# A change to a kernel

A Trainium2 kernel in raw Bass. Each change is traced through the code before it is run; then its result is given, and at the end why.

## The inputs

From the reference program:

~~~python
kernel_name = 'mk_adj_preln_d1_adj_r2_bc9330'
_drawn_inputs = setup_inputs
def setup_inputs(seed: int=0):
    np.random.seed(seed)
    _w = jnp.asarray
    def _rec_inputs():
        import jax
        import jax.numpy as jnp
        _gk = jax.random.key(seed)
        x = -0.0002928 + 1 * jax.random.normal(jax.random.fold_in(_gk, 1), (64, 128, 256), jnp.float32)
        _a = jax.random.bernoulli(jax.random.fold_in(_gk, 2), 0.125, (64, 128, 128))
        adj = _a.astype(jnp.int32)
        return (x, adj)
    x, adj = _rec_inputs()
    def _L0_gnn_setup():
        import jax, jax.numpy as jnp
        import numpy as np
        L = 3
        D = 256
        B, N = (8, 512)
        EPS = 1e-05
        def layernorm(x, gamma, beta):
            mu = jnp.mean(x, axis=-1, keepdims=True)
            var = jnp.var(x, axis=-1, keepdims=True)
            return (x - mu) * jax.lax.rsqrt(var + EPS) * gamma + beta
        key = jax.random.key(seed)
        ks = jax.random.split(key, 12)
        s = 1.0 / np.sqrt(D)
        node_features = jax.random.normal(ks[0], (B, N, D), dtype=jnp.float32)
        adjacency_matrix = jax.random.randint(ks[1], (B, N, N), 0, 2, dtype=jnp.int32)
        return {'node_features': node_features, 'adjacency_matrix': adjacency_matrix, 'attn_w': jax.random.normal(ks[2], (L, 2 * D), dtype=jnp.float32) * (1.0 / np.sqrt(2 * D)), 'attn_b': jax.random.normal(ks[3], (L,), dtype=jnp.float32) * 0.01, 'W1': jax.random.normal(ks[4], (L, D, 4 * D), dtype=jnp.float32) * s, 'b1': jnp.zeros((L, 4 * D), dtype=jnp.float32), 'W2': jax.random.normal(ks[5], (L, 4 * D, D), dtype=jnp.float32) * (1.0 / np.sqrt(4 * D)), 'b2': jnp.zeros((L, D), dtype=jnp.float32), 'g1': jnp.ones((L, D), dtype=jnp.float32), 'beta1': jnp.zeros((L, D), dtype=jnp.float32), 'g2': jnp.ones((L, D), dtype=jnp.float32), 'beta2': jnp.zeros((L, D), dtype=jnp.float32)}
    _L0_gnn_all = _L0_gnn_setup()
    _L0_gnn_in = {k: v for k, v in _L0_gnn_all.items() if k in ('attn_w', 'attn_b', 'W1', 'b1', 'W2', 'b2', 'g1', 'beta1', 'g2', 'beta2')}
    del _L0_gnn_all
    return {'x': x, 'adj': adj, 'L0_gnn_attn_w': _L0_gnn_in['attn_w'], 'L0_gnn_attn_b': _L0_gnn_in['attn_b'], 'L0_gnn_W1': _L0_gnn_in['W1'], 'L0_gnn_b1': _L0_gnn_in['b1'], 'L0_gnn_W2': _L0_gnn_in['W2'], 'L0_gnn_b2': _L0_gnn_in['b2'], 'L0_gnn_g1': _L0_gnn_in['g1'], 'L0_gnn_beta1': _L0_gnn_in['beta1'], 'L0_gnn_g2': _L0_gnn_in['g2'], 'L0_gnn_beta2': _L0_gnn_in['beta2']}
def setup_inputs(seed=0):
    import zlib
    import numpy as np
    out = dict(_drawn_inputs(seed))
    spreads = {'L0_gnn_b1': (0.0, 0.1),
     'L0_gnn_b2': (0.0, 0.1),
     'L0_gnn_g1': (1.0, 0.2),
     'L0_gnn_beta1': (0.0, 0.1),
     'L0_gnn_g2': (1.0, 0.2),
     'L0_gnn_beta2': (0.0, 0.1)}
    factors = {'L0_gnn_attn_b': 64.0}
    for name, (base, spread) in spreads.items():
        noise = np.random.default_rng([zlib.crc32(name.encode()), seed]).standard_normal(out[name].shape)
        drawn = base * np.exp(spread * noise) if base else spread * noise
        out[name] = jnp.asarray(drawn.astype(out[name].dtype))
    for name, factor in factors.items():
        out[name] = (out[name] * factor).astype(out[name].dtype)
    return out
~~~

## The kernel

This version passes the check below. Parts that the changes do not touch are left out, as marked.

~~~python
from contextlib import ExitStack
import concourse.bass as bass
from concourse import mybir
from concourse.alu_op_type import AluOpType as ALU
ACT = mybir.ActivationFunctionType
AX_X = mybir.AxisListType.X
F32 = mybir.dt.float32
# ... lines 8 to 13 stand in the diff
EPS = 1e-5
SLOPE = 0.2
BIG = 3.0e38
POOL_CHUNKS = (0, 7)
LAG = 2
def gnn_kernel(nc, x, adj, attn_w, attn_b, W1, b1, W2, b2, g1, beta1, g2, beta2, out):
    B, N, D = x.shape
    L, _, HID = W1.shape
    assert N == P and D % P == 0 and HID % P == 0 and B % GPI == 0
    ITEMS = B // GPI
    KD = D // P
    KH = HID // P
    BANKS = GPI * D // 512
    PER = GPI // BANKS
    STEPS = L * ITEMS
    assert KH == 8 and ITEMS % 2 == 0 and BANKS == 2 and KD == 2 and GPI * P == 512
    with ExitStack() as ctx:
        def sb(name, shape, dt=F32):
            return ctx.enter_context(nc.sbuf_tensor(name, shape, dt))
        def ps(name, shape):
            return ctx.enter_context(nc.psum_tensor(name, shape, F32))
# ... lines 35 to 41 stand in the diff
        W2hi = sb("W2hi", [P, KH, D], F32R)
        W2lo = sb("W2lo", [P, KH, D], F32R)
        W1raw = sb("W1raw", [P, KD, HID])
        W2raw = sb("W2raw", [P, KH, D])
        ab = sb("ab", [P, L])
        rows = sb("rows", [P, 2, 7, D])
        b1c = sb("b1c", [P, L, KH])
        g1c = sb("g1c", [P, L, KD])
        be1c = sb("be1c", [P, L, KD])
        ident = sb("ident", [P, P])
        xin = sb("xin", [P, GPI, D])
        adjin = sb("adjin", [P, GPI, P], I32)
        ssc = sb("ssc", [P, 2, GPI])
        t = sb("t", [P, P, GPI])
        e = sb("e", [P, GPI, P])
        eT = sb("eT", [P, GPI, P])
# ... lines 58 to 64 stand in the diff
        G = sb("G", [P, 2, TOK])
        Ghi = [sb(f"Ghi{b}", [P, TOK], F32R) for b in range(4)]
        Glo = [sb(f"Glo{b}", [P, TOK], F32R) for b in range(4)]
        junk = sb("junk", [P, 2, D], BF16)
        st0 = sb("st0", [P, GPI, 6])
        st1 = sb("st1", [P, GPI, 6])
        st2 = sb("st2", [P, GPI, 6])
        mv0 = sb("mv0", [P, GPI, 2])
        mv1 = sb("mv1", [P, GPI, 2])
        mv2 = sb("mv2", [P, GPI, 2])
        ve0 = sb("ve0", [P, GPI])
        ve1 = sb("ve1", [P, GPI])
        ve2 = sb("ve2", [P, GPI])
        rs0 = sb("rs0", [P, GPI])
# ... lines 79 to 82 left out
        nmr1 = sb("nmr1", [P, GPI])
# ... lines 84 to 86 left out
        U = ps("U", [P, 2, 512])
        F = ps("F", [P, 2, BANKS, 512])
        T = ps("T", [P, 2, 512])
# ... lines 90 to 93 left out
        cb_ready = sem("cb_ready")
# ... lines 95 to 101 left out
        w2_ready = sem("w2_ready")
        w1_hi = sem("w1_hi")
        w2_hi = sem("w2_hi")
        in_bn = sem("in_bn")
        in_mv = sem("in_mv")
        in_rs = sem("in_rs")
# ... lines 108 to 114 stand in the diff
        sj_stored = sem("sj_stored")
        sj_loaded = sem("sj_loaded")
        t_ready = sem("t_ready")
        max_steps = sem("max_steps")
        exp_done = sem("exp_done")
        et_ready = sem("et_ready")
# ... lines 121 to 124 left out
        bn1 = sem("bn1")
        mv1_done = sem("mv1_done")
        rs1_steps = sem("rs1_steps")
        n1_done = sem("n1_done")
        ht_psum = sem("ht_psum")
# ... lines 130 to 138 left out
        hres_steps = sem("hres_steps")
        x2_done = sem("x2_done")
# ... lines 141 to 150 left out
        G2, BE2, G1, CB, B2 = 2, 3, 4, 5, 6
        def row(l, j):
            return rows[:, l % 2, j, :]
        def row4(l, j):
            return rows[:, l % 2, j, :].unsqueeze(1).broadcast_to([P, GPI, D])
        sj_dram = nc.dram_tensor("sj_dram", [P, GPI], F32, kind="Internal").ap()
        def steps(engine, body):
            for l in range(L):
                head = 3 if l == 0 else 1
                tail = ITEMS - 5 if l == 0 else ITEMS - 3
# ... lines 161 to 165 left out
                for i in range(tail, ITEMS):
                    body(l, i, i % 2)
        def at(l, i, off):
            n = l * ITEMS + i + off
            if isinstance(n, int) and not 0 <= n < STEPS:
                return None
            return n
        def group(l, i, off):
            return (i + off) % ITEMS if isinstance(i, int) else i + off
        def layer(l, i, off):
            return (l * ITEMS + i + off) // ITEMS if isinstance(i, int) else l
        def input_group(l, i, off):
            return i + off if l == 0 and (not isinstance(i, int) or i + off < ITEMS) else None
        def last_of_layer(l, i):
            return isinstance(i, int) and i == ITEMS - 1 and l < L - 1
        def first_of_layer(l, i):
            return l > 0 and isinstance(i, int) and i == 0
        def after(engine, semaphore, value):
            if not isinstance(value, int) or value > 0:
                engine.wait_ge(semaphore, value)
# ... lines 186 to 192 left out
        def _(sp):
            def load(n):
                if not (isinstance(n, int) and n == 0):
                    sp.wait_ge(x0_done, GPI * n)
                    sp.wait_ge(mask_done, n)
# ... lines 198 to 200 left out
            def load_aw(l, done):
                sp.dma_start(rows[:, l % 2, 0:2, :].rearrange("p a d -> p (a d)"),
                             attn_w[l].partition_broadcast(P)).then_inc(done, 16)
            def load_rows(l, done):
                for j, src in ((G2, g2), (BE2, beta2), (G1, g1), (CB, beta1), (B2, b2)):
# ... lines 206 to 217 left out
            with sp.Fori(2, ITEMS) as n:
# ... lines 219 to 225 left out
            sp.wait_ge(x_done, GPI * ITEMS)
# ... lines 227 to 229 left out
            sp.wait_ge(x0_done, GPI * ITEMS)
            sp.dma_start(xin[:, :, :], x_g[0, :, :, :]).then_inc(s_xin, 16)
            with sp.Fori(0, ITEMS - 1) as g:
# ... lines 233 to 235 left out
            for q in range(0, GPI, 2):
                sp.wait_ge(x_done, GPI * (STEPS - 1) + q + 1)
                sp.dma_start(out_g[ITEMS - 1, :, q, :], xs[:, ITEMS - 1, q, :]).then_inc(s_out, 16)
            sp.wait_ge(s_out, 16 * (ITEMS - 1 + GPI))
        @block.gpsimd
        def _(pool):
            nc.gpsimd.memset(ident[:, :], 0.0).then_inc(s_id, 1)
# ... lines 243 to 246 left out
            nc.gpsimd.affine_select(out=ident[:, :], in_=ident[:, :], compare_op=ALU.not_equal, fill=1.0,
                                    base=0, pattern=[[-1, P]], channel_multiplier=1).then_inc(s_id, 1)
            def rstd(n, mv, mv_done, ve, rs, steps_sem):
                pool.wait_ge(mv_done, GPI * (n + 1))
                nc.gpsimd.tensor_tensor(ve[:, :], mv[:, :, 1], epsc[:, :], ALU.add).then_inc(steps_sem, 1)
                pool.wait_ge(steps_sem, 2 * n + 1)
                nc.gpsimd.tensor_tensor(rs[:, :], ve[:, :], mhalf[:, :], ALU.pow).then_inc(steps_sem, 1)
            def rstd1(n):
                pool.wait_ge(mv1_done, GPI * (n + 1))
                after(pool, n1_done, GPI * n)
                nc.gpsimd.tensor_tensor(ve1[:, :], mv1[:, :, 1], epsc[:, :], ALU.add).then_inc(rs1_steps, 1)
                nc.gpsimd.tensor_tensor(nm1[:, :], mv1[:, :, 0], mone[:, :], ALU.mult).then_inc(rs1_steps, 1)
# ... lines 259 to 261 left out
                nc.gpsimd.tensor_tensor(nmr1[:, :], nm1[:, :], rs1[:, :], ALU.mult).then_inc(rs1_steps, 1)
            def w1_lo(l, c0, c1):
                pool.wait_ge(w1_hi, KH * l + c1)
                cols = slice(c0 * P, c1 * P)
                nc.gpsimd.tensor_tensor(W1lo[:, :, cols], W1raw[:, :, cols], W1hi[:, :, cols].bitcast(F32),
                                        ALU.subtract).then_inc(w1_ready, c1 - c0)
            def w2_lo(l, c0, c1):
                pool.wait_ge(w2_hi, KH * l + c1)
                nc.gpsimd.tensor_tensor(W2lo[:, c0:c1, :], W2raw[:, c0:c1, :], W2hi[:, c0:c1, :].bitcast(F32),
                                        ALU.subtract).then_inc(w2_ready, c1 - c0)
            def split_h(n, p):
                after(pool, u_ready, KH * (n - 1))
                for k in range(KD):
                    pool.wait_ge(h_act, 2 * (KD * n + k) + 2)
# ... lines 276 to 281 left out
            rstd(0, mv0, in_mv, ve0, rs0, in_rs)
            w1_lo(0, 0, KH)
            rstd(1, mv0, in_mv, ve0, rs0, in_rs)
            w2_lo(0, 0, 3)
            rstd1(0)
            rstd(2, mv0, in_mv, ve0, rs0, in_rs)
            split_h(0, 0)
            w2_lo(0, 3, KH)
            rstd(3, mv0, in_mv, ve0, rs0, in_rs)
            def output(n, g):
                pool.wait_ge(x_done, GPI * (n + 1))
                pool.wait_ge(s_xin, 16 * (ITEMS + g + 1))
                nc.gpsimd.tensor_tensor(xs[:, g, :, :], xs[:, g, :, :], xin[:, :, :], ALU.add).then_inc(o_ready, 1)
            def body(l, i, p):
                nxt, prev = at(l, i, 1), at(l, i, -1)
                split_g(at(l, i, 0), 0)
                if nxt is not None:
# ... lines 299 to 308 stand in the diff
            steps(pool, body)
            for b in range(BANKS):
                two = slice(b * PER, (b + 1) * PER)
                pool.wait_ge(mv2_done, GPI * (STEPS - 1) + (b + 1) * PER)
                nc.gpsimd.tensor_tensor(ve2[:, two], mv2[:, two, 1], epsc[:, two], ALU.add).then_inc(rs2_steps, 1)
                pool.wait_ge(rs2_steps, 2 * (STEPS - 1) + 2 * b + 1)
                nc.gpsimd.tensor_tensor(rs2[:, two], ve2[:, two], mhalf[:, two], ALU.pow).then_inc(rs2_steps, 1)
        @block.scalar
        def _(act):
            def features(n):
                act.wait_ge(in_nmr, n + 1)
                for q in range(GPI):
# ... lines 321 to 332 stand in the diff
                nc.scalar.dma_start(sj_dram, sij[:, g, GPI:2 * GPI]).then_inc(sj_stored, 16)
            def load_sj(n):
                act.wait_ge(sj_stored, 16 * (n - 1))
                act.wait_ge(exp_done, GPI * n)
                nc.scalar.dma_start(t[:, :, :].rearrange("p j q -> p (j q)"),
                                    sj_dram.rearrange("j q -> (j q)").partition_broadcast(P)).then_inc(sj_loaded, 16)
            def copy_eT(n):
# ... lines 340 to 349 stand in the diff
                after(act, u_ready, KH * (n - 1))
                for k in range(KD):
                    act.wait_ge(ht_psum, KD * n + k + 1)
                    for dst in (hT, Hhi[p]):
                        nc.scalar.activation(dst[:, k, :], T[:, k, :], ACT.Identity, bias=be1c[:, l, k:k + 1],
                                             scale=g1c[:, l, k:k + 1]).then_inc(h_act, 1)
            def w1_hi_part(l, c0, c1):
                act.wait_ge(s_w1raw, 16 * (l + 1))
                if l:
                    act.wait_ge(u_ready, KH * (ITEMS * l - 1) + c1)
                cols = slice(c0 * P, c1 * P)
                nc.scalar.copy(W1hi[:, :, cols], W1raw[:, :, cols]).then_inc(w1_hi, c1 - c0)
            def w2_hi_part(l, c0, c1):
                act.wait_ge(s_w2raw, 16 * (l + 1))
                if l:
                    act.wait_ge(w2_done, KH * (ITEMS * l - 1) + c1)
                nc.scalar.copy(W2hi[:, c0:c1, :], W2raw[:, c0:c1, :]).then_inc(w2_hi, c1 - c0)
            def gelu(n, l, c):
# ... lines 368 to 370 left out
                    wait_glo(act, n, c - 2)
                elif not isinstance(n, int) or n > 0:
                    wait_glo(act, n - 1, KH + c - 2)
                nc.scalar.activation(G[:, c % 2, :], U[:, c % 2, :], ACT.Gelu, bias=b1c[:, l, c:c + 1]).then_inc(gelu_done, 1)
                after(act, w2_done, m - 3)
# ... lines 376 to 424 stand in the diff
            steps(act, body)
            for q in range(1, GPI, 2):
                act.wait_ge(x_done, GPI * (STEPS - 1) + q + 1)
                nc.scalar.dma_start(out_g[ITEMS - 1, :, q, :], xs[:, ITEMS - 1, q, :]).then_inc(s_out, 16)
        @block.vector
        def _(dve):
            dve.wait_ge(s_id, 5)
            def dots(m, g, l, qs=range(GPI)):
                if l:
                    dve.wait_ge(x_done, GPI * (m - ITEMS + 1))
                if l == 2:
                    dve.wait_ge(s_rows2, 16 * 6)
                for q in qs:
                    if l == 0:
                        dve.wait_ge(x0_done, GPI * m + q + 1)
                    for a in range(2):
                        k = 2 * q + a
                        if k >= 2:
                            dve.wait_ge(dots_done, 2 * GPI * m + k - 1)
                        nc.vector.scalar_tensor_tensor(
                            out=junk[:, k % 2, :], in0=xs[:, g, q, :], scalar=1.0, in1=row(l, a), op0=ALU.mult,
                            op1=ALU.mult, accum_out=sij[:, g, a * GPI + q:a * GPI + q + 1]).then_inc(dots_done, 1)
            def statistics0(n):
                dve.wait_ge(s_xin, 16 * (n + 1))
                for q in range(GPI):
                    nc.vector.bn_stats(st0[:, q, :], xin[:, q, :]).then_inc(in_bn, 1)
            def aggregate0(n):
                for q in range(GPI):
                    nc.vector.bn_aggr(mv0[:, q, :], st0[:, q, :]).then_inc(in_mv, 1)
            def minus_mean(n):
                dve.wait_ge(in_rs, 2 * n + 2)
                nc.vector.scalar_tensor_tensor(out=nmr[:, :], in0=mv0[:, :, 0], scalar=-1.0, in1=rs0[:, :],
                                               op0=ALU.mult, op1=ALU.mult).then_inc(in_nmr, 1)
            def mask(n):
                dve.wait_ge(s_adj, 16 * (n + 1))
                nc.vector.scalar_tensor_tensor(
# ... lines 461 to 509 stand in the diff
            def split_g(n, c):
                m = KH * n + c
                dve.wait_ge(gelu_done, 2 * m + 2)
                nc.vector.tensor_tensor(Glo[c % 4][:, :], G[:, c % 2, :], Ghi[c % 4][:, :].bitcast(F32),
                                        ALU.subtract).then_inc(glo_ready, 1)
# ... lines 515 to 531 stand in the diff
                    nc.vector.bn_stats(st2[:, q, :], f_of(p, q)).then_inc(bn2, 1)
            def aggregate2(n):
                for q in range(GPI):
                    nc.vector.bn_aggr(mv2[:, q, :], st2[:, q, :]).then_inc(mv2_done, 1)
            def centre2(n, g, p, l):
                for q in range(GPI):
                    dve.wait_ge(mv2_done, GPI * n + q + 1)
                    nc.vector.scalar_tensor_tensor(out=xs[:, g, q, :], in0=f_of(p, q), scalar=mv2[:, q, 0:1],
                                                   in1=row(l, G2), op0=ALU.subtract, op1=ALU.mult).then_inc(f_free, 1)
            def finish2(n, g, l):
                dve.wait_ge(rs2_steps, 2 * n + 2)
                for q in range(GPI):
                    dve.wait_ge(f_free, GPI * n + q + 1)
                    nc.vector.scalar_tensor_tensor(out=xs[:, g, q, :], in0=xs[:, g, q, :], scalar=rs2[:, q:q + 1],
                                                   in1=row(l, BE2), op0=ALU.mult, op1=ALU.add).then_inc(x_done, 1)
            def w1_lo(l, c0, c1):
                dve.wait_ge(w1_hi, KH * l + c1)
                cols = slice(c0 * P, c1 * P)
                nc.vector.tensor_tensor(W1lo[:, :, cols], W1raw[:, :, cols], W1hi[:, :, cols].bitcast(F32),
                                        ALU.subtract).then_inc(w1_ready, c1 - c0)
            def w2_lo(l, c0, c1):
                dve.wait_ge(w2_hi, KH * l + c1)
                nc.vector.tensor_tensor(W2lo[:, c0:c1, :], W2raw[:, c0:c1, :], W2hi[:, c0:c1, :].bitcast(F32),
                                        ALU.subtract).then_inc(w2_ready, c1 - c0)
            def input_moments(n):
# ... lines 557 to 666 stand in the diff
            last = STEPS - 1
            dve.wait_ge(s_xin, 16 * 2 * ITEMS)
            nc.vector.tensor_tensor(xin[:, :, :], xin[:, :, :],
                                    row4(L - 1, BE2), ALU.add).then_inc(xb_ready, 1)
            lp = last % 2
            dve.wait_ge(hres_steps, 2 * STEPS)
# ... lines 673 to 679 stand in the diff
                    nc.vector.bn_stats(st2[:, q, :], f_of(lp, q)).then_inc(bn2, 1)
                dve.wait_ge(bn2, GPI * last + (b + 1) * PER)
                for q in range(b * PER, (b + 1) * PER):
                    nc.vector.bn_aggr(mv2[:, q, :], st2[:, q, :]).then_inc(mv2_done, 1)
            dve.wait_ge(xb_ready, 1)
            for b in range(BANKS):
                for q in range(b * PER, (b + 1) * PER):
                    dve.wait_ge(mv2_done, GPI * last + q + 1)
                    nc.vector.scalar_tensor_tensor(out=xs[:, ITEMS - 1, q, :], in0=f_of(lp, q), scalar=mv2[:, q, 0:1],
                                                   in1=row(L - 1, G2), op0=ALU.subtract, op1=ALU.mult).then_inc(f_free, 1)
                dve.wait_ge(rs2_steps, 2 * last + 2 * b + 2)
                for q in range(b * PER, (b + 1) * PER):
                    dve.wait_ge(f_free, GPI * last + q + 1)
                    nc.vector.scalar_tensor_tensor(out=xs[:, ITEMS - 1, q, :], in0=xs[:, ITEMS - 1, q, :],
                                                   scalar=rs2[:, q:q + 1], in1=xin[:, q, :], op0=ALU.mult,
                                                   op1=ALU.add).then_inc(x_done, 1)
        @block.tensor
        def _(pe):
            def sj_rows(n):
                pe.wait_ge(dots_done, 2 * GPI * (n + 1))
                for q in range(GPI):
                    last = nc.tensor.transpose(T[:, 0, q * P:(q + 1) * P],
                                               sij[:, n, GPI + q:GPI + q + 1].to_broadcast([P, P]), ident[:, :])
                last.then_inc(sjb_ready, 1)
            def transpose_e(n):
                pe.wait_ge(exp_done, GPI * (n + 1))
                after(pe, h_act, 2 * KD * n)
                for q in range(GPI):
                    last = nc.tensor.transpose(T[:, 1, q * P:(q + 1) * P], e[:, q, :], ident[:, :])
                last.then_inc(et_ready, 1)
            def aggregate(n, g):
                pe.wait_ge(et_copied, n + 1)
                for q in range(GPI):
                    last = nc.tensor.matmul(T[:, q // PER, (q % PER) * D:(q % PER + 1) * D], eT[:, q, :],
# ... lines 714 to 724 stand in the diff
                if first:
                    pe.wait_ge(w1_ready, KH * l + c + 1)
                if c == 0:
                    pe.wait_ge(h_act, 2 * KD * (n + 1))
                after(pe, gelu_done, 2 * (m - 1))
                cols = slice(c * P, (c + 1) * P)
                pairs = [(w, h, k) for w, h in ((W1hi, Hhi[p]), (W1lo, Hhi[p]), (W1hi, Hlo[p])) for k in range(KD)]
                for at_, (w, h, k) in enumerate(pairs):
                    if c == 0 and h is Hlo[p]:
                        pe.wait_ge(h_lo, KD * n + k + 1)
                    last = nc.tensor.matmul(U[:, c % 2, :], w[:, k, cols], h[:, k, :],
                                            start=(at_ == 0), stop=(at_ == len(pairs) - 1))
                last.then_inc(u_ready, 1)
            def w2(n, p, l, c, first):
# ... lines 739 to 741 left out
                if c == 0:
                    after(pe, f_free, GPI * (n - 1))
                pe.wait_ge(gelu_done, 2 * m + 2)
                wait_glo(pe, n, c)
                for b in range(BANKS):
                    last = w2_bank(p, c, b)
                last.then_inc(w2_done, 1)
            def w2_bank(p, c, b):
                for q in range(b * PER, (b + 1) * PER):
                    toks = slice(q * P, (q + 1) * P)
                    pairs = ((Ghi[c % 4], W2hi), (Ghi[c % 4], W2lo), (Glo[c % 4], W2hi))
                    for at_, (g, w) in enumerate(pairs):
                        d0 = (q % PER) * D
                        last = nc.tensor.matmul(F[:, p, b, d0:d0 + D], g[:, toks], w[:, c, :],
                                                start=(c == 0 and q % PER == 0 and at_ == 0),
                                                stop=(c == KH - 1 and q % PER == PER - 1 and at_ == len(pairs) - 1))
                return last
            pe.wait_ge(s_id, 5)
# ... lines 760 to 783 stand in the diff
                for c in range(KH - LAG, KH):
                    if b == 0:
                        pe.wait_ge(gelu_done, 2 * (KH * last_n + c) + 2)
                        wait_glo(pe, last_n, c)
                    last = w2_bank(last_n % 2, c, b)
                last.then_inc(half_done, 1)
# ... lines 790 to 809 left out
~~~

## The check

Each version is built for the chip and then run in the instruction-level simulator with its race detector on. The run must end, and the outputs must be finite and agree with the reference within bounds. A version can fail by a data race, a semaphore race, a deadlock, NaN or inf, wrong values, a read of memory that it has not written, or a refusal by the build. The simulator fills memory that was never written with NaN and refuses most reads of bytes that still belong to an earlier tile. The race detector takes semaphore waits and drains, with what follows from them, as order. Queue order serves between TensorE's matmuls and transposes, except in the row-tile case below; on another engine it does not order a compute instruction's write after an earlier compute instruction's read, whatever the distance. It also counts as data races, when nothing orders them, two engines on one PSUM bank and 32-partition quadrant, reads included; two matmuls from different row tiles of one tiling mode into one bank and quadrant; and two Pool instructions in which different Q7 cores both read or both write the same 16 partitions, the cores being counted from each operand's start partition. A wait on an engine's compute instruction covers its earlier compute instructions. Most reads of SBUF or PSUM bytes last written under another tensor's name are refused, padding included.

## Change 1, to the kernel above

~~~diff
--- before.py
+++ after.py
@@ -8,6 +8,7 @@
 F32R = mybir.dt.float32r
 BF16 = mybir.dt.bfloat16
 I32 = mybir.dt.int32
+U8 = mybir.dt.uint8
 P = 128
 GPI = 4
 TOK = GPI * P
@@ -35,7 +36,7 @@
         def sem(name):
             return ctx.enter_context(nc.semaphore(name))
         xs = sb("xs", [P, ITEMS, GPI, D])
-        masked = sb("masked", [P, ITEMS, GPI, P], BF16)
+        masked = sb("masked", [P, ITEMS, GPI, P], U8)
         sij = sb("sij", [P, ITEMS, 2 * GPI])
         W1hi = sb("W1hi", [P, KD, HID], F32R)
         W1lo = sb("W1lo", [P, KD, HID], F32R)
@@ -58,7 +59,8 @@
         negm = sb("negm", [P, GPI])
         den = sb("den", [P, GPI])
         rden = sb("rden", [P, GPI])
-        r = [sb(f"r{b}", [P, GPI, D]) for b in range(2)]
+        r = sb("r", [P, GPI, D])
+        hres = [sb(f"hres{b}", [P, GPI, D]) for b in range(2)]
         hT = sb("hT", [P, KD, TOK])
         Hhi = [sb(f"Hhi{b}", [P, KD, TOK], F32R) for b in range(2)]
         Hlo = [sb(f"Hlo{b}", [P, KD, TOK], F32R) for b in range(2)]
@@ -108,7 +110,6 @@
         in_nmr = sem("in_nmr")
         x0_done = sem("x0_done")
         mask_done = sem("mask_done")
-        mask_ready = sem("mask_ready")
         dots_done = sem("dots_done")
         s_copied = sem("s_copied")
         sjb_ready = sem("sjb_ready")
@@ -299,10 +300,10 @@
                     rstd1(nxt)
                 if prev is not None:
                     rstd(prev, mv2, mv2_done, ve2, rs2, rs2_steps)
+                if input_group(l, i, 4) is not None:
+                    rstd(input_group(l, i, 4), mv0, in_mv, ve0, rs0, in_rs)
                 if nxt is not None:
                     split_h(nxt, 1 - p)
-                if input_group(l, i, 4) is not None:
-                    rstd(input_group(l, i, 4), mv0, in_mv, ve0, rs0, in_rs)
                 if prev is not None and layer(l, i, -1) == L - 1:
                     output(prev, group(l, i, -1))
                 split_g(at(l, i, 0), KH - 1)
@@ -321,12 +322,21 @@
                     nc.scalar.activation(xs[:, n, q, :], xin[:, q, :], ACT.Relu, bias=nmr[:, q:q + 1],
                                          scale=rs0[:, q:q + 1]).then_inc(x0_done, 1)
             def exps(n):
-                act.wait_ge(max_steps, 2 * (n + 1))
+                act.wait_ge(max_steps, 3 * (n + 1))
                 after(act, et_ready, n)
                 after(act, rden_ready, n)
                 for q in range(GPI):
                     nc.scalar.activation(e[:, q, :], t[:, :, q], ACT.Exp, bias=negm[:, q:q + 1],
                                          accum_out=den[:, q:q + 1]).then_inc(exp_done, 1)
+            def add_si(n, p):
+                act.wait_ge(s_copied, n + 1)
+                if isinstance(n, int) and n < 2:
+                    act.wait_ge(sjb_ready, n + 1)
+                else:
+                    act.wait_ge(sj_loaded, 16 * (n - 1))
+                for q in range(GPI):
+                    rows_q = T[:, 0, q * P:(q + 1) * P] if isinstance(n, int) and n < 2 else t[:, :, q]
+                    nc.scalar.activation(t[:, :, q], rows_q, ACT.Identity, bias=ssc[:, p, q:q + 1]).then_inc(t_ready, 1)
             def store_sj(n, g):
                 act.wait_ge(dots_done, 2 * GPI * (n + 1))
                 after(act, sj_loaded, 16 * (n - 2))
@@ -340,10 +350,10 @@
                 act.wait_ge(et_ready, n + 1)
                 after(act, agg_ready, BANKS * n)
                 nc.scalar.copy(eT[:, :, :], T[:, 1, :].rearrange("p (q j) -> p q j", q=GPI)).then_inc(et_copied, 1)
-            def normalise1(n, p):
+            def normalise1(n):
                 act.wait_ge(rs1_steps, 4 * n + 4)
                 for q in range(GPI):
-                    nc.scalar.activation(r[p][:, q, :], r[p][:, q, :], ACT.Identity, bias=nmr1[:, q:q + 1],
+                    nc.scalar.activation(r[:, q, :], r[:, q, :], ACT.Identity, bias=nmr1[:, q:q + 1],
                                          scale=rs1[:, q:q + 1]).then_inc(n1_done, 1)
             def affine_h(n, l, p):
                 after(act, h_lo, KD * n)
@@ -376,49 +386,56 @@
                 nc.scalar.activation(Ghi[c % 4][:, :], U[:, c % 2, :], ACT.Gelu, bias=b1c[:, l, c:c + 1]).then_inc(gelu_done, 1)
             features(0)
             w1_hi_part(0, 0, KH)
+            add_si(0, 0)
             exps(0)
             copy_eT(0)
             features(1)
             w2_hi_part(0, 0, KH)
-            normalise1(0, 0)
+            normalise1(0)
             act.wait_ge(s_const2, 16 * CONSTS2)
             affine_h(0, 0, 0)
+            add_si(1, 1)
             features(2)
             exps(1)
             store_sj(2, 2)
+            copy_eT(1)
             load_sj(2)
+            features(3)
+            add_si(2, 0)
             def body(l, i, p):
                 n, nxt, far, last = at(l, i, 0), at(l, i, 1), at(l, i, 2), at(l, i, 3)
                 for c in range(KH):
                     gelu(n, l, c)
-                    if c == 0 and nxt is not None:
-                        copy_eT(nxt)
+                    if c == 0 and far is not None:
+                        exps(far)
                     if c == 1:
-                        if input_group(l, i, 3) is not None:
-                            features(input_group(l, i, 3))
                         if last_of_layer(l, i):
                             w1_hi_part(l + 1, 0, 2)
                         if first_of_layer(l, i):
                             w2_hi_part(l, 4, 5)
-                    if c == 2 and far is not None:
-                        exps(far)
-                    if c == 3:
+                    if c == 2 and nxt is not None:
+                        normalise1(nxt)
+                    if c == 3 and last is not None:
+                        store_sj(last, group(l, i, 3))
+                    if c == 4:
                         if nxt is not None:
-                            normalise1(nxt, 1 - p)
-                    if c == 4:
+                            affine_h(nxt, layer(l, i, 1), 1 - p)
                         if last is not None:
-                            store_sj(last, group(l, i, 3))
+                            load_sj(last)
+                    if c == 5:
+                        if input_group(l, i, 4) is not None:
+                            features(input_group(l, i, 4))
                         if last_of_layer(l, i):
                             w1_hi_part(l + 1, 2, 5)
                         if first_of_layer(l, i):
                             w2_hi_part(l, 5, KH)
-                    if c == 5:
-                        if nxt is not None:
-                            affine_h(nxt, layer(l, i, 1), 1 - p)
+                    if c == 6:
+                        if far is not None:
+                            copy_eT(far)
                         if last is not None:
-                            load_sj(last)
-                    if c == 6 and last_of_layer(l, i):
-                        w1_hi_part(l + 1, 5, 7)
+                            add_si(last, 1 - p)
+                        if last_of_layer(l, i):
+                            w1_hi_part(l + 1, 5, 7)
                     if c == KH - 1 and last_of_layer(l, i):
                         w1_hi_part(l + 1, 7, KH)
                         w2_hi_part(l + 1, 0, 4)
@@ -461,49 +478,38 @@
                     out=masked[:, n, :, :], in0=adjin[:, :, :], scalar=-1.0,
                     in1=ident[:, :].unsqueeze(1).broadcast_to([P, GPI, P]), op0=ALU.mult,
                     op1=ALU.is_ge).then_inc(mask_done, 1)
-            def scale_mask(n):
-                dve.wait_ge(mask_done, n + 1)
-                nc.vector.tensor_scalar(masked[:, n, :, :], masked[:, n, :, :], -BIG, None, ALU.mult).then_inc(mask_ready, 1)
             def copy_s(n, g, p, l):
                 dve.wait_ge(dots_done, 2 * GPI * (n + 1))
                 after(dve, t_ready, GPI * (n - 1))
                 nc.vector.tensor_scalar(ssc[:, p, :], sij[:, g, 0:GPI], ab[:, l:l + 1], None, ALU.add).then_inc(s_copied, 1)
-            def score_sums(n, g, p):
-                dve.wait_ge(s_copied, n + 1)
-                if isinstance(n, int) and n < 2:
-                    dve.wait_ge(sjb_ready, n + 1)
-                    after(dve, exp_done, GPI * n)
-                else:
-                    dve.wait_ge(sj_loaded, 16 * (n - 1))
-                for q in range(GPI):
-                    rows = T[:, 0, q * P:(q + 1) * P] if isinstance(n, int) and n < 2 else t[:, :, q]
-                    nc.vector.scalar_tensor_tensor(
-                        out=t[:, :, q], in0=rows, scalar=ssc[:, p, q:q + 1],
-                        in1=masked[:, g, q, :], op0=ALU.add, op1=ALU.add).then_inc(t_ready, 1)
-            def leaky(n):
+            def mask_leaky_max(n, g):
+                dve.wait_ge(mask_done, n + 1 if isinstance(n, int) and n < ITEMS else ITEMS)
                 dve.wait_ge(t_ready, GPI * (n + 1))
+                nc.vector.scalar_tensor_tensor(out=t[:, :, :], in0=masked[:, g, :, :].rearrange("p q j -> p j q"),
+                                               scalar=-BIG, in1=t[:, :, :], op0=ALU.mult,
+                                               op1=ALU.add).then_inc(max_steps, 1)
+                dve.wait_ge(max_steps, 3 * n + 1)
                 nc.vector.scalar_tensor_tensor(out=t[:, :, :], in0=t[:, :, :], scalar=SLOPE, in1=t[:, :, :],
                                                op0=ALU.mult, op1=ALU.max).then_inc(max_steps, 1)
-            def minus_max(n):
-                dve.wait_ge(max_steps, 2 * n + 1)
+                dve.wait_ge(max_steps, 3 * n + 2)
                 nc.vector.tensor_reduce(negm[:, :], t[:, :, :].rearrange("p j q -> p q j"), AX_X, ALU.max,
                                         negate=True).then_inc(max_steps, 1)
             def reciprocal(n):
                 dve.wait_ge(exp_done, GPI * (n + 1))
                 nc.vector.reciprocal(rden[:, :], den[:, :]).then_inc(rden_ready, 1)
-            def residual(n, g, p):
+            def residual(n, g):
                 dve.wait_ge(rden_ready, n + 1)
                 after(dve, ht_psum, KD * n)
-                after(dve, x2_done, n - 1)
+                after(dve, hres_steps, 2 * n)
                 for q in range(GPI):
                     dve.wait_ge(agg_ready, BANKS * n + q // PER + 1)
                     nc.vector.scalar_tensor_tensor(
-                        out=r[p][:, q, :], in0=T[:, q // PER, (q % PER) * D:(q % PER + 1) * D],
+                        out=r[:, q, :], in0=T[:, q // PER, (q % PER) * D:(q % PER + 1) * D],
                         scalar=rden[:, q:q + 1], in1=xs[:, g, q, :], op0=ALU.mult, op1=ALU.add).then_inc(r_done, 1)
-            def statistics1(n, p):
+            def statistics1(n):
                 for q in range(GPI):
                     dve.wait_ge(r_done, GPI * n + q + 1)
-                    nc.vector.bn_stats(st1[:, q, :], r[p][:, q, :]).then_inc(bn1, 1)
+                    nc.vector.bn_stats(st1[:, q, :], r[:, q, :]).then_inc(bn1, 1)
             def aggregate1(n):
                 for q in range(GPI):
                     nc.vector.bn_aggr(mv1[:, q, :], st1[:, q, :]).then_inc(mv1_done, 1)
@@ -515,17 +521,18 @@
             def add_rows(l):
                 nc.vector.tensor_tensor(row(l, CB), row(l, CB), row(l, B2), ALU.add).then_inc(cb_ready, 1)
             def h_rows(n, p, l):
-                dve.wait_ge(ht_psum, KD * (n + 1))
-                nc.vector.tensor_tensor(r[p][:, :, :], r[p][:, :, :], row4(l, G1), ALU.mult).then_inc(hres_steps, 1)
+                dve.wait_ge(n1_done, GPI * (n + 1))
+                after(dve, x2_done, n - 1)
+                nc.vector.tensor_tensor(hres[p][:, :, :], r[:, :, :], row4(l, G1), ALU.mult).then_inc(hres_steps, 1)
                 dve.wait_ge(hres_steps, 2 * n + 1)
-                nc.vector.tensor_tensor(r[p][:, :, :], r[p][:, :, :], row4(l, CB), ALU.add).then_inc(hres_steps, 1)
+                nc.vector.tensor_tensor(hres[p][:, :, :], hres[p][:, :, :], row4(l, CB), ALU.add).then_inc(hres_steps, 1)
             def f_of(p, q):
                 return F[:, p, q // PER, (q % PER) * D:(q % PER + 1) * D]
             def residual2(n, p):
                 dve.wait_ge(hres_steps, 2 * (n + 1))
                 dve.wait_ge(w2_done, KH * (n + 1))
                 nc.vector.tensor_tensor(F[:, p, :, :], F[:, p, :, :],
-                                        r[p][:, :, :].rearrange("p (b q) d -> p b (q d)", q=PER), ALU.add).then_inc(x2_done, 1)
+                                        hres[p][:, :, :].rearrange("p (b q) d -> p b (q d)", q=PER), ALU.add).then_inc(x2_done, 1)
             def statistics2(n, p):
                 dve.wait_ge(x2_done, n + 1)
                 for q in range(GPI):
@@ -557,110 +564,102 @@
                 statistics0(n)
                 dve.wait_ge(in_bn, GPI * (n + 1))
                 aggregate0(n)
-            def scores(n, g, p, l):
-                copy_s(n, g, p, l)
-                score_sums(n, g, p)
-                leaky(n)
-                minus_max(n)
             input_moments(0)
             mask(0)
             minus_mean(0)
-            scale_mask(0)
             dve.wait_ge(s_const, 16 * CONSTS)
             dots(0, 0, 0)
-            scores(0, 0, 0, 0)
+            copy_s(0, 0, 0, 0)
             input_moments(1)
             mask(1)
+            mask_leaky_max(0, 0)
             minus_mean(1)
-            scale_mask(1)
+            dots(1, 1, 0)
+            copy_s(1, 1, 1, 0)
             reciprocal(0)
-            residual(0, 0, 0)
-            statistics1(0, 0)
+            residual(0, 0)
+            statistics1(0)
             dve.wait_ge(bn1, GPI)
             aggregate1(0)
-            dots(1, 1, 0)
             input_moments(2)
             mask(2)
             minus_mean(2)
-            scale_mask(2)
-            scores(1, 1, 1, 0)
+            mask_leaky_max(1, 1)
             dots(2, 2, 0)
+            copy_s(2, 2, 0, 0)
             input_moments(3)
             mask(3)
-            scale_mask(3)
             dve.wait_ge(s_rows, 16 * ROWS)
             add_rows(0)
             add_rows(1)
+            minus_mean(3)
             dve.wait_ge(cb_ready, 2)
             h_rows(0, 0, 0)
+            mask_leaky_max(2, 2)
             def body(l, i, p):
                 n, nxt, far, last, prev = at(l, i, 0), at(l, i, 1), at(l, i, 2), at(l, i, 3), at(l, i, -1)
-                feat, new = input_group(l, i, 3), input_group(l, i, 4)
+                new = input_group(l, i, 4)
                 for c in range(KH):
-                    if c == 5 and prev is not None:
+                    if c == 2 and prev is not None:
                         dve.wait_ge(bn2, GPI * (prev + 1))
-                    if c == 5 and new is not None:
+                    if c == 3 and new is not None:
                         dve.wait_ge(in_bn, GPI * (new + 1))
                     if c not in POOL_CHUNKS:
                         split_g(n, c)
                     if c == 0:
-                        if feat is not None:
-                            minus_mean(feat)
                         if nxt is not None:
                             reciprocal(nxt)
+                            residual(nxt, group(l, i, 1))
+                            statistics1(nxt)
+                            dve.wait_ge(bn1, GPI * (nxt + 1))
                         if first_of_layer(l, i):
                             w1_lo(l, 7, KH)
-                            w2_lo(l, 0, 4)
-                        if far is not None:
-                            scores(far, group(l, i, 2), p, layer(l, i, 2))
-                    if c == 1:
-                        if prev is not None:
-                            residual2(prev, 1 - p)
-                        if nxt is not None:
-                            residual(nxt, group(l, i, 1), 1 - p)
-                    if c == 2:
-                        if nxt is not None:
-                            statistics1(nxt, 1 - p)
-                            dve.wait_ge(bn1, GPI * (nxt + 1))
                         if last is not None:
                             dots(last, group(l, i, 3), layer(l, i, 3), range(1))
                         if nxt is not None:
                             aggregate1(nxt)
-                        if last_of_layer(l, i):
-                            w1_lo(l + 1, 0, 2)
-                    if c == 3:
-                        if first_of_layer(l, i):
-                            w2_lo(l, 4, 5)
                         if last is not None:
                             dots(last, group(l, i, 3), layer(l, i, 3), range(1, GPI))
-                    if c == 4:
+                        if first_of_layer(l, i):
+                            w2_lo(l, 0, 4)
                         if prev is not None:
+                            residual2(prev, 1 - p)
                             statistics2(prev, 1 - p)
-                        if new is not None:
-                            statistics0(new)
-                    if c == 5:
+                    if c == 2:
                         if prev is not None:
                             aggregate2(prev)
                             centre2(prev, group(l, i, -1), 1 - p, layer(l, i, -1))
                         if new is not None:
+                            statistics0(new)
+                        if last_of_layer(l, i):
+                            w1_lo(l + 1, 0, 2)
+                        if first_of_layer(l, i):
+                            w2_lo(l, 4, 5)
+                    if c == 3:
+                        if new is not None:
                             aggregate0(new)
                             mask(new)
+                        if prev is not None:
+                            finish2(prev, group(l, i, -1), layer(l, i, -1))
+                    if c == 4:
+                        if new is not None:
+                            minus_mean(new)
+                        if l == 1 and isinstance(i, int) and i == ITEMS - 1:
+                            dve.wait_ge(cb_ready, L)
+                        if nxt is not None:
+                            h_rows(nxt, 1 - p, layer(l, i, 1))
+                        if last is not None:
+                            copy_s(last, group(l, i, 3), 1 - p, layer(l, i, 3))
+                    if c == 5:
                         if last_of_layer(l, i):
                             w1_lo(l + 1, 2, 5)
                         if first_of_layer(l, i):
                             w2_lo(l, 5, KH)
-                    if c == 6:
-                        if prev is not None:
-                            finish2(prev, group(l, i, -1), layer(l, i, -1))
-                        if new is not None:
-                            scale_mask(new)
                     if c == KH - 1:
                         if l == 1 and isinstance(i, int) and i == ITEMS - 2:
                             add_rows(2)
-                        if l == 1 and isinstance(i, int) and i == ITEMS - 1:
-                            dve.wait_ge(cb_ready, L)
-                        if nxt is not None:
-                            h_rows(nxt, 1 - p, layer(l, i, 1))
+                        if last is not None:
+                            mask_leaky_max(last, group(l, i, 3))
                         if last_of_layer(l, i):
                             w1_lo(l + 1, 5, 7)
             steps(dve, body)
@@ -673,7 +672,7 @@
             for b in range(BANKS):
                 dve.wait_ge(half_done, b + 1)
                 nc.vector.tensor_tensor(F[:, lp, b, :], F[:, lp, b, :],
-                                        r[lp][:, b * PER:(b + 1) * PER, :].rearrange("p q d -> p (q d)"),
+                                        hres[lp][:, b * PER:(b + 1) * PER, :].rearrange("p q d -> p (q d)"),
                                         ALU.add).then_inc(x2_done, 1)
                 dve.wait_ge(x2_done, last + b + 1)
                 for q in range(b * PER, (b + 1) * PER):
@@ -714,11 +713,11 @@
                                             xs[:, g, q, :], start=True, stop=True, skip_group_check=True)
                     if q % PER == PER - 1:
                         last.then_inc(agg_ready, 1)
-            def transpose_h(n, p):
+            def transpose_h(n):
                 pe.wait_ge(n1_done, GPI * (n + 1))
                 for k in range(KD):
                     for q in range(GPI):
-                        last = nc.tensor.transpose(T[:, k, q * P:(q + 1) * P], r[p][:, q, k * P:(k + 1) * P], ident[:, :])
+                        last = nc.tensor.transpose(T[:, k, q * P:(q + 1) * P], r[:, q, k * P:(k + 1) * P], ident[:, :])
                     last.then_inc(ht_psum, 1)
             def w1(n, p, l, c, first):
                 m = KH * n + c
@@ -760,24 +759,26 @@
             sj_rows(0)
             transpose_e(0)
             aggregate(0, 0)
-            transpose_h(0, 0)
+            transpose_h(0)
             pe.wait_ge(h_act, 2)
             sj_rows(1)
+            transpose_e(1)
+            aggregate(1, 1)
             def body(l, i, p):
                 n, nxt, far, prev = at(l, i, 0), at(l, i, 1), at(l, i, 2), at(l, i, -1)
                 first = isinstance(i, int) and i == 0
                 for c in range(KH):
                     w1(n, p, l, c, first)
-                    if c == 0 and nxt is not None:
-                        transpose_e(nxt)
+                    if c == 6 and far is not None:
+                        transpose_e(far)
+                    if c == KH - 1 and far is not None:
+                        aggregate(far, group(l, i, 2))
                     if c >= LAG:
                         w2(n, p, l, c - LAG, first)
                     elif prev is not None:
                         w2(prev, 1 - p, layer(l, i, -1), KH - LAG + c, False)
-                    if c == 1 and nxt is not None:
-                        aggregate(nxt, group(l, i, 1))
-                    if c == 5 and nxt is not None:
-                        transpose_h(nxt, 1 - p)
+                    if c == 4 and nxt is not None:
+                        transpose_h(nxt)
             steps(pe, body)
             last_n = STEPS - 1
             for b in range(BANKS):
~~~

### Trace

1. Hunks in diff order.
 - `U8` is added; `masked` goes BF16 to U8. `r` becomes one buffer, with a pair `hres`.
 - Semaphore `mask_ready` goes.
 - Pool: `rstd(new)` moves ahead of `split_h`.
 - ScalarE: `exps` waits `max_steps` 3(n+1). New `add_si` (reads T bank 0 or `t`, writes `t`, incs `t_ready`). `normalise1` works on `r`. Prologue and body are reordered.
 - VectorE: `scale_mask`, `score_sums`, `leaky` and `minus_max` give way to `mask_leaky_max` (three `max_steps`). `residual`, `statistics1` and `h_rows` use `r`/`hres`. Prologue and body are reordered.
 - TensorE: `transpose_h` reads `r`; `transpose_e` and `aggregate` run one item earlier, at c 6 and 7.

2. Space and values. With ITEMS = 64/4 = 16, `masked` drops from 16384 to 8192 bytes per partition, and one more [4,256] fp32 buffer adds 4096, so use falls. `masked` holds `-adj >= ident`: 1 for no edge, 0 for edge or diagonal, both exact in uint8. Then 1·(-3e38)+t is finite, and the slope and max give about -6e37, as before. Values close.

3. Does `add_si(1)` overwrite `t` while `exps(0)` still reads it, both on ScalarE? Between them `copy_eT(0)` runs `act.wait_ge(et_ready, n + 1)`, and TensorE increments that after `pe.wait_ge(exp_done, GPI * (n + 1))`, i.e. 4. Ordered. For item 2, `load_sj(2)` waits `exp_done` 8, and `add_si(2)` waits `sj_loaded` 16. Ordered.

4. T banks. `add_si(0)` reads bank 0; `aggregate(0, 0)` writes it after `et_copied` 1, a later ScalarE increment. `sj_rows(1)` writes bank 0 after `pe.wait_ge(h_act, 2)`, both k=0 reads. `aggregate(1, 1)` waits `et_copied` 2, issued after `add_si(1)`. In a body trip `transpose_e(far)` waits `h_act` 4·far, covering `affine_h(nxt)`. `copy_eT(far)` is covered by `et_copied` before `aggregate(far)`. The Trainium skill makes a bank shared by two engines in one quadrant a collision, reads included; these waits keep them apart.

5. Single `r`. `residual(n)` waits `ht_psum` 2n and `hres_steps` 2n, so the transposes and `h_rows` of item n-1 have read it. For n = 1 both are 2, met by the prologue. `normalise1` follows `bn_stats` through `mv1_done` and `rs1_steps`. `h_rows(nxt)` overwrites `hres[1-p]` after `x2_done` nxt-1 = n, given by `residual2(prev)` at c 0. Closed.

6. `ssc`, `negm`, `nmr`. `copy_s(2)` takes slot 0 after `t_ready` 4, so `add_si(0)` has read it. `mask_leaky_max(n)` writes `negm` after `t_ready` 4(n+1), increments ScalarE issues after `exps(n-1)`. `minus_mean(3)` follows `features(2)` via `in_rs`, `in_mv`, `s_xin` 64 and the load's `x0_done` 12. All ordered.

7. Prologue progress. `mask_leaky_max(0, 0)` needs `t_ready` 4 from `add_si(0)`, which needs `s_copied` 1 and `sjb_ready` 1; both come from earlier work. `dots(1, 1, 0)` needs `x0_done` 8 from `features(1)`, issued after `copy_eT(0)`; that needs only `exps(0)`. `mask_leaky_max(2, 2)` needs `t_ready` 12; `features(3)` before it needs `in_nmr` 4 from `minus_mean(3)`, already issued. Mask waits for n = 0, 1, 2 are 1, 2, 3, and two, three and four masks are issued by then. The prologue runs through.

8. Mask wait in the body:
 `dve.wait_ge(mask_done, n + 1 if isinstance(n, int) and n < ITEMS else ITEMS)`.
 The conditional covers the whole argument: a Python int below 16 gives n+1, anything else gives 16. Is the argument ever not an int during layer 0? `at` returns `l * ITEMS + i + off`, which is not an int when `i` is a loop register.

9. Is layer 0 partly a run-time loop? `steps` sets `head = 3` and `tail = ITEMS - 5` = 11 for `l == 0`, then finishes with `for i in range(tail, ITEMS)`. Lines 161 to 165 are left out. The printed helpers still say what passes: `input_group` tests `l == 0 and (not isinstance(i, int) or i + off < ITEMS)`, meaningful only if layer 0 sees a non-int `i`. The tail of 5 keeps i+4 inside the layer for such trips, i = 3 to 10.

10. Counting `mask_done`. `mask` increments once per call, and `mask` runs only on VectorE. The prologue issues groups 0 to 3, count 4. Unrolled trips i = 0, 1, 2 run `mask(new)` at c 3 for groups 4, 5, 6, count 7. Their `mask_leaky_max(last)` at c 7 has last = 3, 4, 5 as ints, with waits 4, 5, 6, all met.

11. Trip i = 3, the first in the loop: `mask(7)` at c 3 brings the count to 8. At c 7 `mask_leaky_max(last, ...)` gets a register expression standing for 6; `isinstance(n, int)` is False and the wait is for 16. Can another engine supply eight more? No: masks 8 to 15 are issued by this same VectorE queue, behind this wait. Group 6's mask is present, but the value waited for is 16. The queue stops on itself. If the loop body holds two trips, the first still meets the wait at 8.

12. Consequences. `max_steps` stays at 18, so `exps` of item 6, needing 21, never starts on ScalarE, and TensorE and the loads stall behind it. In layers 1 and 2 the same expression gives 16 properly; only layer 0's loop trips are harmed.

13. Remaining moves. `finish2(prev)` at c 3 needs `rs2_steps`, which Pool issues before waiting on `aggregate0(new)`. `rstd(new)` ahead of `split_h` lets `minus_mean(new)` at c 4 proceed. `W1hi`/`W2hi` refills keep their `u_ready` and `w2_done` waits. No earlier fault appears.

14. Weighing. Buffer and bank orders hold. The self-wait in step 11 is met on every schedule at item 3 of layer 0, before any output is stored. The forecast is a hang; the small doubt is that the loop lines of `steps` are left out.

Verdict before the run: it deadlocks (chance of passing: 4 in 100).

### Result

The version deadlocked.

~~~text
DeadlockException: Deadlock detected!
simulate(): machine quiescent with 17 timeline(s) still parked — deadlock:
  Core 0: DVE waits for an instruction of its own.
  The program has branches, so an instruction said to be still to come may never run.
  Core 0: DVE is stuck at I-4114 (RegisterAlu, just before kernel.py:488): mask_done (Sem120) is 8 and must be >= 16. DVE I-4058 (TensorScalarPtr, kernel.py:477) adds 1 on each pass of its loop, and DVE is stuck in that loop at I-4114; 2 more instructions would add to it.
  Core 0: ACT is stuck at I-1523 (EventSemaphore, just before kernel.py:329): max_steps (Sem127) is 18 and must be >= 21. DVE I-4116 (TensorScalarPtr, kernel.py:488) would add 1, but comes 2 instructions after I-4114, where DVE is stuck; 47 more instructions would add to it.
  Core 0: PE is stuck at I-8105 (Matmult, kernel.py:
~~~

## Trying a fix

Step 11 already found this fault. The message agrees: `mask_done` is 8 and must be >= 16, and DVE I-4058 stands behind the waiting I-4114. `max_steps` 18 against 21 is step 12's stalled `exps`. A repair can wait for n+1 in layer 0's loop and `ITEMS` afterwards.

~~~diff
--- before.py
+++ after.py
@@ -483,6 +483,6 @@
                 after(dve, t_ready, GPI * (n - 1))
                 nc.vector.tensor_scalar(ssc[:, p, :], sij[:, g, 0:GPI], ab[:, l:l + 1], None, ALU.add).then_inc(s_copied, 1)
-            def mask_leaky_max(n, g):
-                dve.wait_ge(mask_done, n + 1 if isinstance(n, int) and n < ITEMS else ITEMS)
+            def mask_leaky_max(n, g, l):
+                dve.wait_ge(mask_done, n + 1 if l == 0 and (not isinstance(n, int) or n < ITEMS) else ITEMS)
                 dve.wait_ge(t_ready, GPI * (n + 1))
                 nc.vector.scalar_tensor_tensor(out=t[:, :, :], in0=masked[:, g, :, :].rearrange("p q j -> p j q"),
@@ -573,5 +573,5 @@
             input_moments(1)
             mask(1)
-            mask_leaky_max(0, 0)
+            mask_leaky_max(0, 0, 0)
             minus_mean(1)
             dots(1, 1, 0)
@@ -585,5 +585,5 @@
             mask(2)
             minus_mean(2)
-            mask_leaky_max(1, 1)
+            mask_leaky_max(1, 1, 0)
             dots(2, 2, 0)
             copy_s(2, 2, 0, 0)
@@ -596,5 +596,5 @@
             dve.wait_ge(cb_ready, 2)
             h_rows(0, 0, 0)
-            mask_leaky_max(2, 2)
+            mask_leaky_max(2, 2, 0)
             def body(l, i, p):
                 n, nxt, far, last, prev = at(l, i, 0), at(l, i, 1), at(l, i, 2), at(l, i, 3), at(l, i, -1)
@@ -660,5 +660,5 @@
                             add_rows(2)
                         if last is not None:
-                            mask_leaky_max(last, group(l, i, 3))
+                            mask_leaky_max(last, group(l, i, 3), l)
                         if last_of_layer(l, i):
                             w1_lo(l + 1, 5, 7)
~~~

Trip i = 3 now waits for 7 with eight masks issued, and each later loop trip keeps that margin of one. The layer 0 tail waits for 15 and then 16; layers 1 and 2 wait for 16, which `mask_done` reaches and keeps. No buffer or semaphore is added. The remaining risk is a fault that the early stop hid, in the loop or at a layer change; the traced orders of `r`, `t` and the T banks make that unlikely. Chance of passing: 88 in 100.

The patched version passed the check.

The run confirms that the per-layer wait lets the program finish with right values; it was not run on a chip. The patch cures the fault and gives up no part of the change. The waits for 16 in layers 1 and 2 add no order, since item 15's wait in layer 0 asked for it on the same queue. "I-4058 stands behind the waiting I-4114" holds for its later passes; this trip's had run.

## Why change 1 failed

A queue cannot wait for increments that it issues later itself; the code and the message bear this out. Before the change, `scale_mask(new)` waited for `n + 1` of its own input group, with no branch on the type of `n`, and ran behind that group's `mask`. A chip would hang too: the Trainium skill's page "Debugging Trainium Hangs" names unsatisfiable semaphore waits as a cause. Not run on a chip.

The trace in hindsight. The verdict before the run was right. Steps 8 to 11 decided it, and they hold, as does step 12's count. Step 9 inferred the rolled loop from `input_group`, since the loop lines of `steps` are left out; the message's "on each pass of its loop" settles it, and the doubt in step 14 closes with it. The patched version keeps the single `r`, the `hres` pair, the U8 mask and the new order of bank accesses, so its pass supports steps 2 to 7 and 13 for the simulator.

To carry over. When a wait value is chosen by `isinstance(n, int)` and its increments come from the same engine, evaluate the non-int branch on the first rolled trip and compare it with the count that engine has issued by then.
